# A change to a kernel

A Trainium2 kernel in raw Bass. Each change is traced through the code before it is run; then its result is given, and at the end why.

## The inputs

The reference program's inputs, by name, type and shape:

~~~text
x: float32 [64, 32, 256]
ctx_1024: float32 [64, 257, 256]
mask_BxS2_bf1: bool [64, 257]
L0_xattn_ln_x_g: float32 [256]
L0_xattn_ln_x_b: float32 [256]
L0_xattn_ln_l_g: float32 [256]
L0_xattn_ln_l_b: float32 [256]
L0_xattn_qn_g: float32 [64]
L0_xattn_kn_g: float32 [64]
L0_xattn_Wq: float32 [256, 1024]
L0_xattn_Wkv: float32 [256, 2048]
L0_xattn_Wout: float32 [1024, 256]
L0_xattn_bout: float32 [256]
L0_attn_Wq: float32 [256, 256]
L0_attn_Wk: float32 [256, 256]
L0_attn_Wv: float32 [256, 256]
L0_attn_Wo: float32 [256, 256]
L0_attn_qn_w: float32 [16]
L0_attn_kn_w: float32 [16]
L0_ffn_gate_w: float32 [256, 64]
L0_ffn_shared_gate_w: float32 [256, 1]
L0_ffn_shared_gate_up_w: float32 [256, 1024]
L0_ffn_shared_down_w: float32 [512, 256]
L0_ffn_expert_gate_up_w: float32 [64, 256, 256]
L0_ffn_expert_down_w: float32 [64, 128, 256]
L1_xattn_wq: float32 [256, 16, 64]
L1_xattn_wk: float32 [256, 16, 64]
L1_xattn_wv: float32 [256, 16, 64]
L1_xattn_wo: float32 [16, 64, 256]
L1_xattn_bo: float32 [256]
L1_attn_c_attn_w: float32 [768, 256]
L1_attn_c_attn_b: float32 [768]
L1_attn_q2l_w: float32 [32, 16]
L1_attn_q2l_b: float32 [32]
L1_attn_kv2l_w: float32 [32, 16]
L1_attn_kv2l_b: float32 [32]
L1_attn_l2o_w: float32 [16, 32]
L1_attn_l2o_b: float32 [16]
L1_attn_wqk_w: float32 [32, 32]
L1_attn_wqk_b: float32 [32]
L1_attn_cproj_w: float32 [256, 256]
L1_attn_cproj_b: float32 [256]
L1_ffn_weight: float32 [256, 256]
L1_ffn_aux_weight1: float32 [256, 256]
L1_ffn_aux_weight2: float32 [256, 256]
L1_ffn_bias: float32 [256]
~~~

## The kernel

This version passes the check below. Parts that the changes do not touch are left out, as marked.

~~~python
from collections import namedtuple
from contextlib import ExitStack, contextmanager
import numpy as np
import concourse.bass as bass
from concourse import mybir
F32 = mybir.dt.float32
BF16 = mybir.dt.bfloat16
U32 = mybir.dt.uint32
F32R = mybir.dt.float32r
U8 = mybir.dt.uint8
ALU = mybir.AluOpType
ACT = mybir.ActivationFunctionType
AX = mybir.AxisListType
P = 128
B, S, D = 64, 32, 256
# ... lines 16 to 18 left out
H, DH = 16, 64
INNER = H * DH
NP_ = INNER // P
# ... lines 22 to 24 left out
GB = 8
NG = B // GB
GT = GB * S
# ... lines 28 to 39 left out
        self.all = ctx.enter_context(nc.psum_tensor("banks", [P, 8, 512], F32))
        self.bank = [self.all[:, 2 * i:2 * i + 2, :] for i in range(4)]
# ... lines 42 to 78 left out
def inv_root(nc, pool, neg_half, out, value, scale, shift, op, done_scaled, n_scaled, done):
    nc.gpsimd.tensor_scalar(out, value, scale, shift, ALU.mult, op).then_inc(done_scaled, 1)
# ... lines 81 to 114 left out
def past(engine, sem, value):
    if not isinstance(value, int) or value > 0:
        engine.wait_ge(sem, value)
# ... lines 118 to 175 left out
    def keys(n, k, i, banks=key_bank):
# ... lines 177 to 245 left out
    def keys(n, k, i, banks=key_bank):
# ... lines 247 to 316 left out
        def past(engine, sem, value):
            if not isinstance(value, int) or value > 0:
                engine.wait_ge(sem, value)
# ... lines 320 to 770 left out
def cross_keyed(kit, stage, weights, front, plain, after):
# ... lines 772 to 778 left out
    with kit.stage() as st:
        own = kit.buffers(
            st, oT=([P, NP_, GT], F32), mix=([P, FC, H, GT], F32), r_hi=([P, 2, KF, D], F32R), r_lo=([P, 2, KF, D], F32R),
# ... lines 782 to 796 left out
        with nc.Block(no_gpsimd_drain=True) as block:
# ... lines 798 to 924 left out
            def _(act):
                f = keyed_scalar(front, act)
                def exps(n, i):
                    act.wait_ge(s.ntop, n * 2 + (i + 1))
                    for c in (2 * i, 2 * i + 1):
                        nc.scalar.activation(m.score[:, c, :], m.score[:, c, :], ACT.Exp, bias=m.ntop[:, c:c + 1], accum_out=m.mass[:, c:c + 1]).then_inc(s.p, 1)
# ... lines 931 to 937 left out
                def mixed(n, j):
                    for f, done in enumerate((s.mix0, s.mix1)):
                        act.wait_ge(s.mix_ps, n * FC + (f + 1))
                        nc.scalar.copy(m.mix[:, f, :, j * S:(j + 1) * S], mix_bank[f].rearrange("p (h q) -> p h q", h=H)).then_inc(done, 1)
                def group(g, is_in):
                    for j in range(GB):
                        n, k = g * GB + j, j % 2
                        if j > 0 or n == 0:
                            exps(n, 0)
                            exps(n, 1)
# ... lines 948 to 964 left out
                    for i in range(0, NP_ // 2, 2):
                        if is_in(GB):
                            exps(g * GB + GB, i // 2)
# ... lines 968 to 971 left out
            def _(pe):
# ... lines 973 to 999 left out
                def mix(n, k, f, loads):
                    part = slice(f * P, (f + 1) * P)
                    if f == 0:
                        pe.wait_ge(s.r_lo, n + 1)
                        pe.wait_ge(stack_in[k], loads * 64)
                    terms = [(r[:, k, t, part], p[:, t, :], done, n * KF + (t + 1)) for t, r, p, done in (
                        (0, m.r_hi, m.p_hi, s.p_hi), (0, m.r_lo, m.p_hi, None), (1, m.r_hi, m.p_hi, s.p_hi), (1, m.r_lo, m.p_hi, None),
                        (0, m.r_hi, m.p_lo, s.p_lo), (1, m.r_hi, m.p_lo, s.p_lo))]
                    terms.append((m.tails[:, k, part], m.p_tail[:], s.t_lo, n + 1))
                    for at, (lhsT, rhs, done, count) in enumerate(terms):
                        if f == 0 and done is not None:
                            pe.wait_ge(done, count)
                        mm = nc.tensor.matmul(mix_bank[f], lhsT, rhs, start=(at == 0), stop=(at == len(terms) - 1))
                    mm.then_inc(s.mix_ps, 1)
                def project(g, more):
                    pe.wait_ge(s.mix0, (g + 1) * GB)
                    pe.wait_ge(s.mix1, (g + 1) * GB)
                    pe.wait_ge(s.rkb, (g + 1) * (GB * 2) + (2 if more else 0))
                    pe.wait_ge(s.ss, (g + 1) * GB + (2 if more else 0))
                    for i in range(NP_ // 2):
                        if i >= 2:
                            pe.wait_ge(s.o_dve if i % 2 else s.o_act, g * (NP_ // 4) + i // 2)
                        for pr in (2 * i, 2 * i + 1):
                            for half in range(2):
                                h = 2 * pr + half
                                for f in range(FC):
                                    mm = nc.tensor.matmul(key_bank[i % 2][half * DH:(half + 1) * DH, (pr % 2) * GT:(pr % 2 + 1) * GT],
                                                          wm.wv[:, f, h * DH:(h + 1) * DH], m.mix[:, f, place(h), :], start=(f == 0), stop=(f == FC - 1),
                                                          skip_group_check=True)
                        mm.then_inc(s.o_ps, 1)
                    for i in range(GT // P):
                        for pr in range(NP_):
                            if i == 0 and pr % 2 == 0:
                                pe.wait_ge(s.o_dve if pr // 2 % 2 else s.o_act, g * (NP_ // 4) + (pr // 4 + 1))
                            mm = nc.tensor.matmul(out_bank[i][:, 0:D], m.oT[:, pr, i * P:(i + 1) * P], wm.wo[:, pr, :], start=(pr == 0), stop=(pr == NP_ - 1))
                        mm.then_inc(s.x_ps, 1)
                def group(g, is_in):
                    for j in range(GB):
# ... lines 1038 to 1056 left out
                        mix(n, k, 0, uses(g, j, 2))
# ... lines 1058 to 1061 left out
                        mix(n, k, 1, 0)
                        if is_in(j + 1):
                            scores(n + 1, 1 - k, (j + 1) % GB, (n + 1) // QB + 1)
                    project(g, is_in(GB))
                groups(pe, group)
def cross_plain(kit, stage, kept, weights, w_q, norm, turning, after):
# ... lines 1068 to 1072 left out
    with kit.stage() as st:
        with ExitStack() as before:
            rotary = RotaryProducts(kit, before, turning)
        m = kit.buffers(
            st, mix=([P, FC, H, GT], F32), qT=([P, NP_, GT], F32), qk=([P, FC, GB, H, S], F32),
# ... lines 1078 to 1091 left out
        def past(engine, sem, value):
            if value > 0:
                engine.wait_ge(sem, value)
# ... lines 1095 to 1099 left out
        with nc.Block(no_gpsimd_drain=True) as block:
# ... lines 1101 to 1119 left out
            def _(dve):
# ... lines 1121 to 1202 left out
                rotary.take(dve)
                total(0)
                added(0)
                rotary.biases(dve)
                rotary.rest(dve)
# ... lines 1208 to 1210 left out
                rotary.low(dve)
# ... lines 1212 to 1279 left out
            def _(act):
# ... lines 1281 to 1286 left out
                def exps(n, h):
                    k = n % 2
                    act.wait_ge(s.ntop, n * 2 + (h + 1))
                    if h == 0:
                        past(act, s.pT_ps, (n - 1) * KF)
                    for c in range(h * HALF, (h + 1) * HALF):
                        nc.scalar.activation(m.prob[:, k, c, :], score[h][:, c - h * HALF, 0:CTX], ACT.Exp, bias=m.ntop[:, k, c:c + 1],
                                             accum_out=m.mass[:, k, c:c + 1]).then_inc(s.p, 1)
# ... lines 1295 to 1299 left out
                def mixed(n, j):
                    for f, done in enumerate((s.mix0, s.mix1)):
                        act.wait_ge(s.mix_ps, n * FC + (f + 1))
                        nc.scalar.activation(m.mix[:, f, :, j * S:(j + 1) * S], kit.bank[3][:, f, :].rearrange("p (h q) -> p h q", h=H), ACT.Identity,
# ... lines 1304 to 1308 left out
                def step(g, j, n, inside, more):
                    if inside:
# ... lines 1311 to 1315 left out
                        exps(n + 1, 0)
                        exps(n + 1, 1)
                        mixed(n, j)
                    elif more:
# ... lines 1320 to 1322 left out
                        exps(n + 1, 0)
                        mixed(n, j)
                        exps(n + 1, 1)
# ... lines 1326 to 1332 left out
                rotary.load(act)
                rotary.take_rest(act)
                rotary.high(act)
                rotary.mid(act)
# ... lines 1337 to 1340 left out
                exps(0, 0)
                exps(0, 1)
# ... lines 1343 to 1345 left out
            def _(pe):
# ... lines 1347 to 1381 left out
                def mix(n):
                    k = n % 2
                    pe.wait_ge(s.r_lo, n + 1)
                    past(pe, s.mix0, n)
                    past(pe, s.mix1, n)
                    for f in range(FC):
                        part = slice(f * P, (f + 1) * P)
                        terms = [(w[:, k, t, part], p[:, t, :], done, n * KF + (t + 1)) for t, w, p, done in (
                            (0, m.r_hi, m.p_hi, s.p_hi), (0, m.r_lo, m.p_hi, None), (1, m.r_hi, m.p_hi, s.p_hi), (1, m.r_lo, m.p_hi, None),
                            (0, m.r_hi, m.p_lo, s.p_lo), (1, m.r_hi, m.p_lo, s.p_lo))]
                        for at, (lhsT, rhs, done, count) in enumerate(terms):
                            if f == 0 and done is not None:
                                pe.wait_ge(done, count)
                            mm = nc.tensor.matmul(kit.bank[3][:, f, :], lhsT, rhs, start=(at == 0), stop=(at == len(terms) - 1))
                        mm.then_inc(s.mix_ps, 1)
# ... lines 1397 to 1416 left out
                def project(g):
                    pe.wait_ge(s.mix0, (g + 1) * GB)
                    pe.wait_ge(s.mix1, (g + 1) * GB)
                    for i in range(NP_ // 2):
                        if i >= 2:
                            pe.wait_ge(s.o_dve if i % 2 else s.o_act, g * (NP_ // 4) + i // 2)
                        for pr in (2 * i, 2 * i + 1):
                            for half in range(2):
                                h = 2 * pr + half
                                for f in range(FC):
                                    mm = nc.tensor.matmul(spread[half * DH:(half + 1) * DH, i % 2, (pr % 2) * GT:(pr % 2 + 1) * GT],
                                                          wm.wv[:, f, h * DH:(h + 1) * DH], m.mix[:, f, h, :], start=(f == 0), stop=(f == FC - 1),
                                                          skip_group_check=True)
                        mm.then_inc(s.o_ps, 1)
                    for i in range(GN):
                        for pr in range(NP_):
                            if i == 0 and pr % 2 == 0:
                                pe.wait_ge(s.o_dve if pr // 2 % 2 else s.o_act, g * (NP_ // 4) + (pr // 4 + 1))
                            mm = nc.tensor.matmul(kit.bank[3][:, i, 0:D], oT[:, pr, i * P:(i + 1) * P], wm.wo[:, pr, :], start=(pr == 0), stop=(pr == NP_ - 1))
                        mm.then_inc(s.x_ps, 1)
                def step(g, j, n, inside, more):
                    if inside:
# ... lines 1439 to 1453 left out
                        mix(n)
                    elif more:
# ... lines 1456 to 1460 left out
                        mix(n)
                        scores(n + 1, 1)
                    else:
                        probs_T(n)
                        mix(n)
                rotary.products(pe)
                pe.wait_ge(rotary.s.out1, 3)
# ... lines 1468 to 1476 left out
                groups(step, project)
class PlainWeights:
    rotary = False
# ... lines 1480 to 1493 left out
class RotaryWeights:
    rotary = True
# ... lines 1496 to 1604 left out
def self_attention(kit, stage, weights, norm, ahead, extra, after):
    nc = kit.nc
    X = kit.X
    rotary, wm = weights.rotary, weights.m
# ... lines 1609 to 1611 left out
    QK = 1024 if rotary else 512
    GN = GT // P
    with kit.stage() as st:
# ... lines 1615 to 1617 left out
        if rotary:
# ... lines 1619 to 1624 left out
        s = kit.sems(stage, "zero one masked gain qb xl xlT_ps xlT qk_ps v_ps sq raw v ss scaled rss lat cosed turned qk qT_ps kT_ps qrT qrT_ps qT kT s_ps "
                     "top shift p mass rmass prob pT y_ps yT o_ps biased x_add passed")
        n_zero = 1 if rotary else 2
# ... lines 1628 to 1631 left out
        def past(engine, sem, value):
            if value > 0:
                engine.wait_ge(sem, value)
# ... lines 1635 to 1637 left out
        with nc.Block(no_gpsimd_drain=True) as block:
            @block.vector
            def _(dve):
                if rotary:
# ... lines 1642 to 1659 left out
                def queries_keys(n):
                    if rotary:
# ... lines 1662 to 1672 left out
                def shifted(n):
# ... lines 1674 to 1677 left out
                    nc.vector.tensor_tensor(m.score[:].rearrange("p (a c) k -> p a c k", a=BT), score,
                                            m.top[:].rearrange("p (a c) -> p a c", a=BT).unsqueeze(3).to_broadcast([P, BT, HC, S]), ALU.subtract).then_inc(s.shift, 1)
# ... lines 1680 to 1689 left out
                def add(n):
                    dve.wait_ge(s.o_ps, n + 1)
                    if rotary:
# ... lines 1693 to 1695 left out
                def step(n, has):
                    if has(1):
                        shifted(n + 1)
                    if has(-1):
                        add(n - 1)
                    if has(1):
                        softmax(n + 1)
                    if has(6):
                        rows(n + 6)
                    if has(3):
                        queries_keys(n + 3)
                    if has(4):
                        if rotary:
# ... lines 1709 to 1711 left out
                if rotary:
# ... lines 1713 to 1720 left out
            def _(pool):
                def inner(n):
                    if rotary:
                        pool.wait_ge(s.lat, n * 2 + 2)
                        past(pool, s.qk, n)
                        lat, turn = (x[:].rearrange("p h (i e) -> p h i e", e=2) for x in (r.lat, r.turn))
                        for e in range(2):
                            nc.gpsimd.tensor_tensor(turn[:, :, :, e], lat[:, :, :, 1 - e], wm.sin[:, e, :].unsqueeze(1).to_broadcast([P, 2 * H, 16]), ALU.mult).then_inc(s.turned, 1)
                    else:
                        pool.wait_ge(s.ss, n + 1)
                        past(pool, s.qk, n - 1)
                        inv_root(nc, pool, kit.neg_half[:, 0:2 * H], r.rss[:, n % 2, :], r.ss[:], 1.0 / 16, float(np.finfo(np.float32).eps), ALU.add, s.scaled, n + 1, s.rss)
                def bias(n):
                    pool.wait_ge(s.xl, n + 1)
                    nc.gpsimd.tensor_tensor(X[:, n, :], X[:, n, :], wm.bo[:], ALU.add).then_inc(s.biased, 1)
                def step(n, has):
                    if rotary and has(2):
                        bias(n + 2)
                    if has(4):
                        inner(n + 4)
                    if has(-2) and n % GN == 1:
                        after.root(pool, n - 3, GN, (n - 3) // GN)
                if rotary:
                    nc.gpsimd.memset(r.one[:], 1.0).then_inc(s.one, 1)
                    pool.wait_ge(weights.loaded, weights.count)
                if not rotary:
                    nc.gpsimd.memset(m.v[:], 0.0).then_inc(s.zero, 1)
                    nc.gpsimd.memset(m.qk[:], 0.0).then_inc(s.zero, 1)
                ahead(pool)
                steps(step)
                after.root(pool, NT - GN, GN, NG - 1)
            @block.scalar
            def _(act):
                def rows_T(n):
                    act.wait_ge(s.xlT_ps, n + 1)
                    past(act, s.qk_ps, (n - 1) * (2 if rotary else 1))
                    nc.scalar.copy(m.xlT[:, n % 2].rearrange("p f t -> p (f t)"), kit.psum(0)[:, 0:D]).then_inc(s.xlT, 1)
                def inner(n):
                    if rotary:
                        past(act, s.turned, n * 2)
                        for i in range(2):
                            act.wait_ge(s.qk_ps, n * 2 + i + 1)
                            if i == 1:
                                act.wait_ge(s.cosed, n * 2 + 1)
                            nc.scalar.copy(r.lat[:, i * H:(i + 1) * H, :], kit.psum(2 + i).rearrange("p (h l) -> p h l", h=H)).then_inc(s.lat, 1)
                    else:
                        act.wait_ge(s.qk_ps, n + 1)
                        past(act, s.ss, n)
                        nc.scalar.activation(r.sq[:], kit.psum(2), ACT.Square).then_inc(s.sq, 1)
                        past(act, s.qk, n - 1)
                        nc.scalar.copy(r.raw[:, n % 2], kit.psum(2)).then_inc(s.raw, 1)
                def values(n):
                    act.wait_ge(s.v_ps, n + 1)
                    if n == 0:
                        act.wait_ge(s.zero, n_zero)
                    past(act, s.y_ps, n - VB + 1)
                    src = kit.psum(1)[:, D:2 * D].rearrange("p (a i e) -> p a i e", i=2, e=EV)
                    dst = m.v[:, n % VB].rearrange("p (a i) l -> p a i l", i=2)
                    for i in range(2):
                        nc.scalar.copy(dst[:, :, i, i * EV:(i + 1) * EV], src[:, :, i, :]).then_inc(s.v, 1)
                def queries_T(n):
                    act.wait_ge(s.qT_ps, n + 1)
                    if rotary:
                        past(act, s.qrT_ps, n)
                        nc.scalar.copy(r.qrT[:], kit.psum(2)).then_inc(s.qrT, 1)
                    else:
                        act.wait_ge(s.gain, 1)
                        past(act, s.s_ps, n - 1)
                        nc.scalar.activation(m.qT[:, n % 2].rearrange("p c t -> p (c t)"), kit.psum(2), ACT.Identity, scale=r.gain[:]).then_inc(s.qT, 1)
                def keys_T(n):
                    act.wait_ge(s.kT_ps, n + 1)
                    past(act, s.s_ps, n - 1)
                    nc.scalar.copy(m.kT[:, n % 2].rearrange("p c t -> p (c t)"), kit.psum(3)).then_inc(s.kT, 1)
                def latent_T(n):
                    act.wait_ge(s.qrT_ps, n + 1)
                    if n == 0:
                        act.wait_ge(s.qb, 1)
                    past(act, s.s_ps, n - 1)
                    nc.scalar.activation(m.qT[:, n % 2].rearrange("p c t -> p (c t)"), kit.psum(2), ACT.Identity, bias=r.qb[:], scale=LS).then_inc(s.qT, 1)
                def exps(n):
                    act.wait_ge(s.shift, n + 1)
                    past(act, s.pT, n)
                    nc.scalar.activation(m.prob[:].rearrange("p h k -> p (h k)"), m.score[:].rearrange("p h k -> p (h k)"), ACT.Exp).then_inc(s.p, 1)
                def mix_T(n):
                    act.wait_ge(s.y_ps, n + 1)
                    past(act, s.o_ps, n)
                    nc.scalar.copy(m.yT[:].rearrange("p f (b q) -> p b f q", b=BT), mixed).then_inc(s.yT, 1)
# ... lines 1808 to 1826 stand in the diff
                        extra.second_copy(act)
                steps(step)
            @block.tensor
            def _(pe):
                def rows_T(n):
                    pe.wait_ge(s.xl, n + 1)
                    past(pe, s.xlT, n)
                    for f in range(FC):
                        mm = nc.tensor.transpose(kit.psum(0)[:, f * P:(f + 1) * P], m.xl[:, n % 2, f * P:(f + 1) * P], kit.ident[:])
                    mm.then_inc(s.xlT_ps, 1)
                def product(out, n, columns, bias):
                    if rotary:
                        nc.tensor.matmul(out, r.one[:], wm.b[:, columns], start=True, stop=False)
                    for f in range(FC):
                        mm = nc.tensor.matmul(out, m.xlT[:, n % 2, f, :], w[:, f, columns], start=(f == 0 and not rotary), stop=(f == FC - 1))
                    return mm
                def values(n):
                    pe.wait_ge(s.xlT, n + 1)
                    past(pe, s.x_add, n - 4)
                    past(pe, s.v, n * 2)
                    product(kit.psum(1)[:, D:2 * D], n, slice(QK, QK + D), rotary).then_inc(s.v_ps, 1)
                def project(n):
                    pe.wait_ge(s.xlT, n + 1)
                    past(pe, s.qT, n - 1)
                    past(pe, s.kT, n - 1)
                    if rotary:
                        past(pe, s.lat, n * 2)
                        past(pe, s.cosed, n * 2)
                    else:
                        past(pe, s.raw, n)
                    for i in range(QK // 512):
                        product(kit.psum(2 + i), n, slice(i * 512, (i + 1) * 512), rotary).then_inc(s.qk_ps, 1)
                def queries_keys_T(n, more):
                    pe.wait_ge(s.qk, n + 1)
                    if more:
                        if rotary:
                            pe.wait_ge(s.lat, n * 2 + 4)
                            pe.wait_ge(s.cosed, n * 2 + 4)
                        else:
                            pe.wait_ge(s.raw, n + 2)
                    for i, done in enumerate((s.qT_ps, s.kT_ps)):
                        for c in range(HC):
                            mm = nc.tensor.transpose(kit.psum(2 + i)[:, c * P:(c + 1) * P], m.qk[:, n % 2, (i * HC + c) * BT:(i * HC + c + 1) * BT, :].rearrange("p h l -> p (h l)"), kit.ident[:])
                        mm.then_inc(done, 1)
                def latent_T(n):
                    pe.wait_ge(s.qrT, n + 1)
                    nc.tensor.matmul(kit.psum(2), wm.wqk[:], r.qrT[:], start=True, stop=True).then_inc(s.qrT_ps, 1)
                def scores(n):
                    if n == 0 and extra is not None:
                        pe.wait_ge(extra.w, 1)
                    pe.wait_ge(s.qT, n + 1)
                    pe.wait_ge(s.kT, n + 1)
                    past(pe, s.yT, n - 1)
                    if rotary:
                        if n == 0:
                            pe.wait_ge(s.masked, 1)
                        for a in range(BT):
                            nc.tensor.matmul(kit.all[:, 4 + a, 0:P], kit.ident16[:], r.causal[:].rearrange("p c k -> p (c k)"), start=True, stop=False, skip_group_check=True)
                    for c in range(HC):
                        for b in range(BT):
                            for a in range(BT):
                                rows, tokens = slice(a * S, (a + 1) * S), slice(b * S, (b + 1) * S)
                                mm = nc.tensor.matmul(score[tokens, a, c, :], m.qT[rows, n % 2, c, tokens], m.kT[rows, n % 2, c, tokens],
                                                      start=not rotary, stop=True, skip_group_check=True)
                    mm.then_inc(s.s_ps, 1)
                def mix(n, more):
                    pe.wait_ge(s.pT, n + 1)
                    if more:
                        pe.wait_ge(s.shift, n + 2)
                    for f in range(FC):
                        for i in range(2):
                            for a in range(BT):
                                for b in range(BT):
                                    rows, part, h = slice(b * S, (b + 1) * S), slice(a * S, (a + 1) * S), f * 2 * BT + 2 * a + i
                                    mm = nc.tensor.matmul(mixed[part, b, f, :], m.v[rows, n % VB, h, :], m.pT[rows, n % 2, place(h), :],
                                                          start=(i == 0), stop=(i == 1), skip_group_check=True)
                    mm.then_inc(s.y_ps, 1)
                def output(n):
                    pe.wait_ge(s.yT, n + 1)
                    pe.wait_ge(s.v, min(n + 5, NT) * 2)
                    past(pe, s.x_add, n)
                    for f in range(FC):
                        mm = nc.tensor.matmul(kit.psum(1)[:, 0:D], m.yT[:, f, :], wm.wo[:, f, :], start=(f == 0), stop=(f == FC - 1))
                    mm.then_inc(s.o_ps, 1)
                def step(n, has):
                    if has(1):
                        scores(n + 1)
                    if has(2):
                        queries_keys_T(n + 2, has(3))
                    if has(5):
# ... lines 1917 to 1929 stand in the diff
                        extra.second_product(pe)
                if rotary:
                    pe.wait_ge(s.one, 1)
                pe.wait_ge(weights.loaded, weights.count)
                steps(step)
class MapWeights:
    def __init__(self, kit, stack):
        self.kit = kit
        self.m = kit.buffers(stack, wT=([P, FC, D], F32), a1T=([P, FC, D], F32), a2=([P, FC, D], F32), b=([P, D], F32), a12=([P, FC, D], F32), w=([P, FC, D], F32))
        self.loaded, self.count = kit.semaphore("map_loaded"), 64
        self.a12_ps, self.a12, self.w_ps, self.w = (kit.semaphore(f"map_{n}") for n in ("a12_ps", "a12", "w_ps", "w"))
        self.bank = [kit.psum(6), kit.psum(7)]
    def load(self, engine):
        m, d = self.m, self.kit.dram
        for sb, src in ((m.wT, d.weightT), (m.a1T, d.aux1T), (m.a2, d.aux2)):
            engine.dma_start(sb[:], src.rearrange("(f p) n -> p f n", p=P)).then_inc(self.loaded, 16)
        engine.dma_start(m.b[:], d.map_b.partition_broadcast(P)).then_inc(self.loaded, 16)
    def product(self, lhsT, rhs, bank, done):
        for i in range(FC):
            for f in range(FC):
                mm = self.kit.nc.tensor.matmul(bank[:, i * D:(i + 1) * D], lhsT[:, f, i * P:(i + 1) * P], rhs[:, f, :], start=(f == 0), stop=(f == FC - 1))
        mm.then_inc(done, 1)
    def first_product(self, pe):
        pe.wait_ge(self.loaded, self.count)
        self.product(self.m.a1T, self.m.a2, self.bank[0], self.a12_ps)
    def second_product(self, pe):
        pe.wait_ge(self.a12, 1)
        self.product(self.m.wT, self.m.a12, self.bank[1], self.w_ps)
    def first_copy(self, act):
        act.wait_ge(self.a12_ps, 1)
        self.kit.nc.scalar.copy(self.m.a12[:], self.bank[0].rearrange("p (f n) -> p f n", f=FC)).then_inc(self.a12, 1)
    def second_copy(self, act):
        act.wait_ge(self.w_ps, 1)
        self.kit.nc.scalar.copy(self.m.w[:], self.bank[1].rearrange("p (f n) -> p f n", f=FC)).then_inc(self.w, 1)
def tanh_map(kit, weights, norm):
    nc, d = kit.nc, kit.dram
    X = kit.X
    TB, AHEAD = 4, 3
    with kit.stage() as st:
        wm = weights.m
        m = kit.buffers(st, xl=([P, TB, D], F32), xlT=([P, TB, FC, P], F32), h=([P, TB, D], F32), y=([P, TB, D], F32), out=([P, TB, D], F32))
        s = kit.sems("map", "xl xlT_ps xlT h_ps h y out")
        stored = kit.several("map", "stored", TB)
        def past(engine, sem, value):
            if value > 0:
                engine.wait_ge(sem, value)
        with nc.Block(no_gpsimd_drain=True) as block:
            @block.sync
            def _(sp):
                for n in range(NT):
                    sp.wait_ge(s.out, n + 1)
                    sp.dma_start(d.out_tiles[n], m.out[:, n % TB, :]).then_inc(stored[n % TB], 16)
                for k in range(TB):
                    sp.wait_ge(stored[k], 16 * (NT // TB))
            @block.vector
            def _(dve):
                def rows(n):
                    past(dve, s.xlT_ps, n - TB + 1)
                    norm.rows(m.xl[:, n % TB, :], n).then_inc(s.xl, 1)
                norm.ready(dve, NG)
                for n in range(TB):
                    rows(n)
                for n in range(NT):
                    dve.wait_ge(s.h_ps, n + 1)
                    past(dve, s.y, n - TB + 1)
                    nc.vector.tensor_tensor(m.h[:, n % TB, :], kit.psum(4 + n % TB)[:, 0:D], wm.b[:], ALU.add).then_inc(s.h, 1)
                    if n + TB < NT:
                        rows(n + TB)
            @block.gpsimd
            def _(pool):
                for n in range(NT):
                    pool.wait_ge(s.y, n + 1)
                    past(pool, stored[n % TB], 16 * (n // TB))
                    nc.gpsimd.tensor_tensor(m.out[:, n % TB, :], X[:, n, :], m.y[:, n % TB, :], ALU.add).then_inc(s.out, 1)
            @block.scalar
            def _(act):
                def rows_T(n):
                    act.wait_ge(s.xlT_ps, n + 1)
                    past(act, s.h_ps, n - TB + 1)
                    nc.scalar.copy(m.xlT[:, n % TB].rearrange("p f t -> p (f t)"), kit.psum(n % TB)[:, 0:D]).then_inc(s.xlT, 1)
# ... lines 2010 to 2066 left out
def route(kit, weights, norm, kept, early):
# ... lines 2068 to 2074 left out
    with kit.stage() as st:
# ... lines 2076 to 2081 left out
        s = kit.sems("moe", "c_set xl ring_ps ring lg_ps logit best rest chosen place_ps far keep placed place key spot address shift e sgate_e sgate1 sgate weighed mass rmass w "
# ... lines 2083 to 2085 left out
        with nc.Block(no_gpsimd_drain=True) as block:
# ... lines 2087 to 2099 left out
            def _(dve):
# ... lines 2101 to 2176 left out
                nc.vector.tensor_tensor(share, share, m.best[:, :, 0:1].to_broadcast([P, NT, E_]), ALU.subtract).then_inc(s.shift, 1)
# ... lines 2178 to 2234 left out
            def _(act):
# ... lines 2236 to 2275 left out
                act.wait_ge(s.shift, 1)
# ... lines 2277 to 2282 left out
            def _(pe):
# ... lines 2284 to 2329 left out
                def inner(n, part):
                    g, i = n // SN, n % SN
                    if i == 0 and part == 0:
                        pe.wait_ge(s.ring, RING["rows", g, 1] + 1)
                    if n > 0:
                        pe.wait_ge(s.gated if part == 0 else s.up, n)
                    for f in range(FC):
                        mm = nc.tensor.matmul(kit.psum(4 + part), wm.sgu[:, f, part * IS + i * P:part * IS + (i + 1) * P], m.xlT[:, f, g * GS:(g + 1) * GS], start=(f == 0), stop=(f == FC - 1))
                    mm.then_inc(s.gate_ps if part == 0 else s.up_ps, 1)
# ... lines 2339 to 2353 left out
                inner(0, 0)
                logits(1)
                inner(0, 1)
                places(0)
                inner(1, 0)
                rows_T(2, 0)
                rows_T(2, 1)
                inner(1, 1)
# ... lines 2362 to 2364 left out
                inner(2, 0)
                rows_T(3, 0)
                rows_T(3, 1)
                inner(2, 1)
# ... lines 2369 to 2371 left out
                inner(3, 0)
                inner(3, 1)
                places(3)
                keys_T(2)
                inner(4, 0)
                inner(4, 1)
                keys_T(3)
                for n in range(5, 8):
                    inner(n, 0)
                    inner(n, 1)
                for g in range(GN):
# ... lines 2383 to 2391 left out
                    for n in range(SN * (g + 2), min(SN * (g + 3), SN * GN)):
                        inner(n, 0)
                        inner(n, 1)
# ... lines 2395 to 2500 left out
def build(nc, dram):
    d = dram
    with ExitStack() as ctx:
        kit = Kit(nc, ctx, dram)
        with kit.stage() as outer:
            norms = named({stage: Norm(kit, stage, outer) for stage in ("sa0", "moe", "lq1", "sa1", "map")})
            kept = kit.buffers(outer, token=([CAP, E_], U32), address=([P, NT, TOPK], U32))
            with kit.stage() as st:
                plain = PlainWeights(kit, st)
                with kit.stage() as inner:
                    kit.last_kT = inner.enter_context(nc.sbuf_tensor("last_kT", [P, NP_, B], F32))
                    cross = CrossWeights(kit, inner, "xa0", True)
                    front = KeyedFront(kit, inner, "xa0", cross)
                    latent_queries(kit, cross, front, lambda engine: cross.load(engine, d.Wkv[:, INNER:2 * INNER], d.Wout, d.bout))
                    cross_keyed(kit, "xa0", cross, front, plain, norms.sa0)
                mix = MixtureWeights(kit, st)
                self_attention(kit, "sa0", plain, norms.sa0, mix.load, None, norms.moe)
                mixture(kit, kept, mix, norms.moe)
            with kit.stage() as st:
                turning = RotaryWeights(kit, st)
                with kit.stage() as inner:
                    cross = CrossWeights(kit, inner, "xa1", False)
# ... lines 2523 to 2578 left out
~~~

## The check

Each version is built for the chip and then run in the instruction-level simulator with its race detector on. The run must end, and the outputs must be finite and agree with the reference within bounds. A version can fail by a data race, a semaphore race, a deadlock, NaN or inf, wrong values, a read of memory that it has not written, or a refusal by the build. The simulator fills memory that was never written with NaN and refuses most reads of bytes that still belong to an earlier tile.

## Change 1, to the kernel above

~~~diff
--- before.py
+++ after.py
@@ -1808,19 +1808,28 @@
                 def step(n, has):
                     if has(2):
                         queries_T(n + 2)
-                    if has(1):
+                    if rotary and has(1):
                         exps(n + 1)
                     if has(2):
                         keys_T(n + 2)
+                    if not rotary and has(1):
+                        exps(n + 1)
                     if has(5):
                         rows_T(n + 5)
-                    if has(0):
-                        mix_T(n)
-                    if rotary and has(2):
-                        latent_T(n + 2)
-                    if has(4):
-                        values(n + 4)
-                        inner(n + 4)
+                    if rotary:
+                        if has(0):
+                            mix_T(n)
+                        if has(2):
+                            latent_T(n + 2)
+                        if has(4):
+                            values(n + 4)
+                            inner(n + 4)
+                    else:
+                        if has(4):
+                            inner(n + 4)
+                            values(n + 4)
+                        if has(0):
+                            mix_T(n)
                     if extra is not None and n == -4:
                         extra.first_copy(act)
                     if extra is not None and n == -3:
@@ -1917,13 +1926,20 @@
                         rows_T(n + 5)
                     if has(-1):
                         output(n - 1)
-                    if has(0):
-                        mix(n, has(1))
-                    if rotary and has(2):
-                        latent_T(n + 2)
-                    if has(4):
-                        values(n + 4)
-                        project(n + 4)
+                    if rotary:
+                        if has(0):
+                            mix(n, has(1))
+                        if has(2):
+                            latent_T(n + 2)
+                        if has(4):
+                            values(n + 4)
+                            project(n + 4)
+                    else:
+                        if has(4):
+                            project(n + 4)
+                            values(n + 4)
+                        if has(0):
+                            mix(n, has(1))
                     if extra is not None and n == -4:
                         extra.first_product(pe)
                     if extra is not None and n == -3:
~~~

### Trace

1. The diff, hunk by hunk.
   - ACT `step`, exps: the plain path runs `exps(n + 1)` after `keys_T(n + 2)`. Touches `m.prob`, `m.kT`, PSUM bank 3, `shift`, `pT`, `kT_ps`.
   - ACT `step`, tail: the plain path becomes `inner(n+4)`, `values(n+4)`, `mix_T(n)`; the rotary branch lists its former order. Touches banks 2, 1 and the `mixed` banks, `r.sq`, `r.raw`, `m.v`, `m.yT`.
   - PE `step`: the plain path becomes `project(n+4)`, `values(n+4)`, `mix(n)`; the rotary branch keeps its order. Touches `m.xlT`, banks 2 and 1, the `mixed` banks.
   No shape, operand, increment or wait value changes. The definitions of `has`, `steps`, `VB` and `mixed`, and much of DVE, are left out.

2. Rotary path. ACT before: `queries_T, exps, keys_T, rows_T, mix_T, latent_T, values, inner`. ACT after, with `rotary` true: identical. PE likewise. `build` passes `None` as `extra` for "sa0". Only the plain call matters.

3. Does `m.xlT` get overwritten while `values` still reads it? `rows_T(n)` on ACT guards with `past(act, s.qk_ps, (n - 1) * 1)`. For `rows_T(2)` this is `qk_ps >= 1`, so `project(0)` has finished. Before the change `values(0)` preceded `project(0)` on PE, so that count covered both readers of slot 0. Now `values(0)` follows `project(0)` and `qk_ps` no longer covers it.
   Two other orders remain. ACT ran `values(0)` in step -4, with `act.wait_ge(s.v_ps, n + 1)`, before `rows_T(2)` in step -3. Also `rows_T(2)` waits `xlT_ps >= 3`, set by a PE transpose issued after `values(0)`; the Trainium skill's TensorE page states that matmuls start and complete in program order. A middle trip, step 5: `rows_T(10)` reuses slot 0 of `rows_T(8)`; `values(8)` was awaited by ACT in step 4 through `v_ps >= 9`. Last, `rows_T(15)` in step 10 follows `values(13)` of step 9 (`NT` is 64*32/128 = 16). The lost cover is replaced.

4. Was `zero` reached through the old order? `values(0)` on ACT waits `act.wait_ge(s.zero, n_zero)` with `n_zero` 2, and formerly stood before `inner(0)`; so `raw >= 1` implied that both Pool memsets were finished. Now `raw` 1 can come first. Apart from its memset, `m.v` is written only by `values`, still behind the wait. `m.qk` is written by DVE `queries_keys`, whose waits are left out.
   The printed path that remains: Pool runs both memsets before `steps(step)`, and `inner(0)` on Pool produces `s.rss` through `inv_root`. Normalised queries and keys need `r.rss`. The Trainium skill states that the GPSIMD queue is strict FIFO per Q7 core and that an instruction completes only when all eight cores are done, so a completed `rss` implies the earlier memset is done on every core. The consumer's wait on `rss` is unseen, but `r.rss` has no other printed producer in this path. This is a small residual doubt and no demonstrated fault.

5. Bank 1, halves `[0:D]` (output) and `[D:2*D]` (values). PE step 5: `output(4)` waits `yT >= 5`, `v >= min(9, 16) * 2 = 18`, `x_add >= 4`. So ACT has copied `values(8)` before PE writes. Then `values(9)` waits `x_add >= 5`, so DVE has finished `add(4)`, and `v >= 18`. ACT `values(9)` reads only after `v_ps >= 10`, hence after `add(4)`: no ACT and DVE reads collide. The order of `output(n-1)` before `values(n+4)` is unchanged. In the tail, `output(15)` waits `v >= 32`, the final count.

6. Banks 2 and 3. `project(n+4)` at step 5 is `project(9)`: `qT >= 8` and `kT >= 8` are `queries_T(7)`, `keys_T(7)`, which ACT runs in step 5 before anything reordered; `raw >= 9` is from step 4. Then `queries_keys_T(8, True)` in step 6 waits `raw >= 10`, so ACT `inner(9)` has left bank 2; `sq` precedes `raw` on ACT's FIFO.
   When `project` runs out, step 12 writes `queries_keys_T(14)` and step 13 writes `queries_keys_T(15)` with no project between. In step 13 `scores(14)` comes first and waits `qT >= 15` and `kT >= 15`, so both copies are finished. Ordered.

7. Score and `mixed` banks. `scores(6)` in step 5 waits `yT >= 5`, so `mix_T(4)` is done. `mix(5, True)` waits `shift >= 7`, so DVE has read `scores(6)`. `scores(7)` in step 6 waits `yT >= 6`, so the later `mix_T(5)` is awaited explicitly. `mix(15, False)` waits `pT >= 16`, which follows the last `exps` and hence the last shift. Placing other PE work before `mix` adds no writer to these banks.

8. `m.v` and `m.pT`. `mix(0)` has no wait on `v`. `values(4)` now precedes it and waits `v >= 8`, stronger than before. In the tail, step 15 has `output(14)`, which waits `v >= 32`, before `mix(15)`.
   Overwriting: ACT `values(n+4)` waits `y_ps >= n + 5 - VB`. With `VB` 5 that is a step already past. With `VB` 4 it asks for `mix(n)`, now later on PE; see step 9. `m.pT`: `softmax(n+1)` reuses the slot of `mix(n-1)`, and DVE's `shifted(n+1)` needs `scores(n+1)`, issued on PE after `mix(n-1)`. Closed by completion order on PE.

9. Is there a cycle of waits? Step 5, ACT:
   - `queries_T(7)` and `keys_T(7)` need PE's transposes, which need `qk >= 8` and `raw >= 9` from step 4.
   - `exps(6)` needs `shift >= 7`, DVE's first work in step 5 after `scores(6)`.
   - `rows_T(10)` needs PE's transpose, issued before `output`.
   - `inner(9)` needs `qk_ps >= 10`: `project(9)` needs only the items above and step 4. It also needs `ss >= 9` and `qk >= 8`, from DVE step 4.
   - `values(9)` needs `v_ps >= 10`; PE `values(9)` needs `add(4)`, behind `output(4)`, which needs `yT >= 5` from ACT step 4.
   - `mix_T(5)` needs `y_ps >= 6` and `o_ps >= 5`.
   PE `mix(5)` needs `pT >= 6` (DVE step 4) and `shift >= 7`, nothing from ACT `values(9)`. So even with `VB` 4 the wait is met. DVE's `softmax(6)` needs `exps(6)`, which precedes `inner(9)` on ACT; the statistics of 9 come after it on DVE. No cycle.

10. Start and end. Step -4: `project(0)` needs `xlT >= 1` only, then `values(0)`; ACT `inner(0)` then `values(0)` follow the same order as PE. Step -2: `project(2)` needs `qT >= 1`, from ACT `queries_T(0)` earlier in that step. At the end `has(4)` is false, so `mix` and `mix_T` stand alone.

11. `r.raw`, `r.sq`, `m.prob`, `m.yT`: `inner` keeps `past(act, s.ss, n)` and `past(act, s.qk, n - 1)`, `exps` keeps `past(act, s.pT, n)`, `mix_T` keeps `past(act, s.o_ps, n)`. Each guard is explicit and none leaned on the moved calls.

12. Weighing. Two implied orders were lost: `qk_ps` covering `values`' read of `xlT`, and `raw` covering the memset of `m.qk`. The first is the riskiest access and is closed by `act.wait_ge(s.v_ps, n + 1)` one step earlier on ACT. The second is closed through Pool's FIFO and `rss`, with the consumer's line unseen. No cycle or bank conflict follows. The forecast is a pass.

Verdict before the run: it passes the check (chance of passing: 90 in 100).

### Result

The version failed with a data race.

~~~text
PsumBankConflict: PSUM bank conflict (core 0): PE WRITE(banks) and the earlier DVE READ(banks) both use PSUM bank 4, partitions 0-31, and nothing orders them: the earlier instruction is DVE instruction #2383 and engine PE is only synchronized with DVE instructions through #2380.
Prior Instruction I-23025 : DVE TensorTensor wait:S[sa0_top]>=1 out=[dt.float32@score_22981_set:[[512, 128], [1, 512]]] in=[dt.float32@banks_set+2048:[[4096, 128], [512, 4], [1, 128]], dt.float32@top_22982_set:[[16, 128], [1, 16], [0, 32]]] op=AluOpType.subtract  update:S[sa0_shift]++1
Current Instruction I-24172 :  PE Matmult wait:S[sa0_kT]>=2 out=[dt.float32@banks_set+2048:[[4096, 32], [1, 32]]] in=[dt.float32@kT_22980_set+512:[[1024, 32], [1, 32]], dt.float32@qT_22979_set+512:[[1024, 32], [1, 32]]] start_tensor_calc=True stop_tensor_calc=True tile_size=(32, 32) tile_position=(0, 0) 
~~~

## Trying a fix

The DVE line (`sa0_top` >= 1, updates `sa0_shift`) is `shifted(0)`, reading the score banks. The PE line (`sa0_kT` >= 2) is `scores(1)`, overwriting bank 4. Formerly ACT ran `exps(0)`, with its wait `shift >= 1`, before `keys_T(1)` in step -1, so `kT >= 2` implied that read was finished. The first hunk puts `keys_T(1)` first, and the implication is gone. From `scores(2)` on, the preceding `mix(n - 2, True)` waits `shift >= n`; before `scores(1)` no mix exists, and `past(pe, s.yT, n - 1)` waits for nothing. PE must therefore wait for `shift >= n` before `scores(n)`. Placing it in `scores` names the real reader and keeps the new ACT order. No other printed reader of these banks loses its cover.

~~~diff
--- before.py
+++ after.py
@@ -1886,4 +1886,5 @@
                     pe.wait_ge(s.qT, n + 1)
                     pe.wait_ge(s.kT, n + 1)
+                    past(pe, s.shift, n)
                     past(pe, s.yT, n - 1)
                     if rotary:
~~~

`scores(1)` now waits for `shift >= 1`, after which `shifted(0)` has left all score banks. `shifted(n - 1)` needs scores issued one PE step earlier, so the wait should close no cycle; for n >= 2 it repeats one in `mix`, also on the rotary path. The failing run had already passed the first writes of both `m.qk` slots. The remaining risk is a later hidden race in left-out DVE lines or the reordered tail, judged small. Chance of passing: 90 in 100.

The patched version passed the check.

The run confirms that `past(pe, s.shift, n)` closes the race and that nothing hidden behind it fails the check; the patched version was not run on a chip. That the wait closes no cycle could not be settled from the printed lines, since part of `shifted` and of DVE's other work is left out; that the run ended shows it. It cures the fault and keeps the whole change. On the rotary path the wait adds nothing, since `exps` still precedes `keys_T` there. Restoring that order on the plain path would also mend it, but would take back the first hunk.

## Why change 1 failed

The rule from the code: PE may overwrite the score banks with `scores(n)` only after DVE's `shifted(n-1)` has read them. Before the change the first trip was protected only through ACT's in-order queue.

On a chip (not run) the order is equally missing: if the accesses overlap, the Trainium skill's PSUM page gives `PSUM_COLLISION` and wrong reads; an earlier PE write could also replace tile 0's scores.

The trace in hindsight. Step 7 went wrong. It tested `scores(6)` and `scores(7)` and cited `mix(5, True)`, a cover that exists only once a `mix` has run. It never traced `scores(1)` in step 0, where the waits left are `qT >= 2` and `kT >= 2`. Asking what `kT` had implied before the first hunk would have shown the loss.

Step 11 holds for the four buffers it names but stops short: it looked at the guards of the moved calls themselves, not at what PE learned through the increments around them. Step 12 counted two lost implied orders and missed this third; its line that no bank conflict follows is therefore false. Step 10 visited the first trips for `project`, `values` and `inner`, but not for `scores`. The `xlT` argument in step 3 holds on recount.

To carry over. When a call that waits is moved behind a call that increments on the same in-order queue, list what each waiter on that increment learned through the old order. Test the first trip separately, where `past` waits vanish and covers from later loop bodies have not yet run.
